# A change to a kernel

A Trainium2 kernel in raw Bass. Each change is traced through the code before it is run; then its result is given, and at the end why.

## The inputs

From the reference program:

~~~python
kernel_name = 'mk_perceiver_d1_seqx_r4_82c844'
~~~

The reference program's inputs, by name, type and shape:

~~~text
x: float32 [1, 256, 512]
ctx_2048: float32 [1, 4096, 512]
L0_xattn_Wq: float32 [512, 512]
L0_xattn_bq: float32 [512]
L0_xattn_Wkv: float32 [512, 1024]
L0_xattn_bkv: float32 [1024]
L0_xattn_Wp: float32 [512, 512]
L0_xattn_bp: float32 [512]
L0_attn_W_D_Q: float32 [512, 384]
L0_attn_W_U_Q: float32 [384, 2048]
L0_attn_W_Q_R: float32 [384, 1024]
L0_attn_W_D_KV: float32 [512, 128]
L0_attn_W_U_K: float32 [128, 2048]
L0_attn_W_K_R: float32 [512, 1024]
L0_attn_W_U_V: float32 [128, 2048]
L0_attn_W_O: float32 [2048, 512]
L0_ffn_w_gate: float32 [2048, 512]
L0_ffn_w_up: float32 [2048, 512]
L0_ffn_w_down: float32 [512, 2048]
~~~

## The kernel

This version passes the check below. Parts that the changes do not touch are left out, as marked.

~~~python
from contextlib import ExitStack
import math
import numpy as np
import concourse.bass as bass
from concourse import mybir
F32 = mybir.dt.float32
BF16 = mybir.dt.bfloat16
F16 = mybir.dt.float16
I32 = mybir.dt.int32
ALU = mybir.AluOpType
ACT = mybir.ActivationFunctionType
AX = mybir.AxisListType.X
P = 128
D = 512
N = 256
QT = N // P
M = 4096
KC = D // P
H, HD = 16, 32
G = 4
HG = H // G
TOK = 512
STEPS = M // TOK
SLOTS = 2 * HG
UNITS = H * QT
SCW = 1024
NCH = M // SCW
MAGIC = 12582912.0
EPS = 1e-5
F16_TOP = 16384.0
TINY = 1e-30
LN255 = math.log(255.0)
BY_DVE = (0,)
NH, DH, DR = 16, 128, 64
DCQ, DCV = 384, 128
QC = DCQ // P
I = 2048
IB = I // P
def build(nc, x, ctxT, wkv, bkvT, wq, bq, wp, bp, wdq, wuq, wqr, wdkv, wuk, wkr, wuv, wo,
          wg, wu, wd, ident, identb, rotate, cosT, sinT, had, out):
    with ExitStack() as es:
        sk_dram = nc.dram_tensor("key_scales", [G, P, P], F32).ap()
        ARENA = 208896 // 4
        arena = es.enter_context(nc.sbuf_tensor("arena", [P, ARENA], F32))
        top = [0]
        def at(off, shape, dt=F32):
            n = int(np.prod(shape)) * (2 if dt in (BF16, F16) else 4)
            ap = arena[:, off // 4:(off + n) // 4]
            if dt != F32:
# ... lines 50 to 55 left out
        def place(nbytes):
            off = top[0]
            top[0] += (nbytes + 31) // 32 * 32
            assert top[0] <= ARENA * 4, top[0]
            return off
# ... lines 61 to 74 left out
        EXTENTS = 2 + STEPS + 2 * (G - 1)
        def small(shape, dt=F32, name=[0]):
            name[0] += 1
            return es.enter_context(nc.sbuf_tensor(f"small{name[0]}", [P] + shape, dt))
# ... lines 79 to 87 left out
        vI = at(o_vi, [2, 32, P], BF16)
        w16 = [[at(o_wkv + 1024 * (2 * v + part), [KC, P], F16) for part in range(2)] for v in range(2)]
        k32 = at(o_k32, [2, TOK])
        kb = at(o_kb, [2, TOK], BF16)
# ... lines 92 to 123 left out
        ebias = small([2])
        rsum = small([UNITS, 2])
        rtot = small([UNITS])
        rinv = small([UNITS])
        ps = es.enter_context(nc.psum_tensor("ps", [P, 8, 512], F32))
        def sem(name):
            return es.enter_context(nc.semaphore(name))
        ld_ctx = [sem(f"ld_ctx{j}") for j in range(STEPS)]
        ld_wkv = [sem("ld_wk"), sem("ld_wv")]
        xm, xr_, xs, xhi, xlo = (sem(n) for n in (
            "absmax_done", "absmax_spread", "split_scale", "high_parts", "low_parts"))
        ld_x, ld_wq, ld_const, ld_bq = sem("ld_x"), sem("ld_wq"), sem("ld_const"), sem("ld_bq")
        ld_skb = [sem(f"ld_skb{b}") for b in range(3)]
# ... lines 137 to 161 left out
        WCH = 2048
# ... lines 163 to 192 left out
        xn3 = pT2.rearrange("p a b c -> p (a b c)").rearrange("p (a b) -> p a b", a=QT)
        assert rest + 24064 <= o_p and o_ctx + 73728 + 8192 <= o_skb
        qbT = at(o_p, [NH, N])
        v2 = at(o_p + 16384, [QT, NH * DH])
# ... lines 197 to 212 left out
        MEAN_AT = (0, 6, 12)
        BF = 92
# ... lines 215 to 230 left out
        def rope_after(n):
            r = n - (UQ0 - 1)
            return r if 0 <= r < NROPE else None
        def rope_raw(r):
            return JOBS[KR0 + r][0]
# ... lines 236 to 245 left out
            eng.sem_inc(done, 1)
        def pairs(dst, w, src, kc, blocks):
            return [(dst[:, b:b + 2, :], [(lambda k, m=m: w(k, m), src, kc) for m in (b, b + 1)])
                    for b in range(0, blocks, 2)]
        def jobs():
            x_of = lambda k: xnT2[:, k, :]
            q_of = lambda k: qccT[:, k, :]
            c_of = lambda k: qccT[:, QC, :]
            col = lambda name: (lambda k, m: mla[name][:, k, m * P:(m + 1) * P])
            out = [(qccT[:, 0:2, :], [(lambda k, m=m: mla["dq"][:, k, m * P:(m + 1) * P], x_of, KC) for m in (0, 1)]),
                   (qccT[:, 2:4, :], [(lambda k: mla["dq"][:, k, 2 * P:3 * P], x_of, KC),
                                      (lambda k: mla["dkv"][:, k, :], x_of, KC)])]
            out += pairs(krT, col("kr"), x_of, KC, NH // 2)
            out += pairs(qrT, col("qr"), q_of, QC, NH // 2)
            out += pairs(kbT, lambda k, m: mla["uk"][:, m * P:(m + 1) * P], c_of, 1, NH)
            out += pairs(qbT, col("uq"), q_of, QC, NH)
            for t in range(QT):
                for c in range(4):
                    out.append((v2[:, t, c * 512:(c + 1) * 512],
                                [(lambda k, t=t: qccT[:, QC, t * P:(t + 1) * P],
                                  lambda k, c=c: mla["uv"][:, c * 512:(c + 1) * 512], 1)]))
            return out
        JOBS = jobs()
        NJ = len(JOBS)
        KR0, QR0, UK0, UQ0, V0 = 2, 6, 10, 18, 26
        NROPE = NH // 2
        need_w = {0: ["dq"], 1: ["dkv"], KR0: ["kr"], QR0: ["qr"], UK0: ["uk"], UQ0: ["uq"], V0: ["uv"]}
        block = es.enter_context(nc.Block())
        SLOT0, SLOT_END = -SLOTS, UNITS + 3
        def tasks(s):
            g = (s + SLOTS) // SLOTS
            i = (s + SLOTS) % SLOTS
            return [(g, 2 * i), (g, 2 * i + 1)] if g < G else []
        def skb_half(h, half):
            return 2 * h + half
        def weights_extent(g, v):
            return v if g == 0 else STEPS + 2 * g + v
        def ctx_extent(j):
            return 2 + j
        def extent(e):
            if 2 <= e < 2 + STEPS:
                tok = slice((e - 2) * TOK, (e - 1) * TOK)
                return stage[(e - 2) % len(stage)], [part[:, :, tok] for part in ctx16]
            return wstage[e % 2], w16[e % 2]
        def weights_due(s):
            g, i = (s + SLOTS) // SLOTS, (s + SLOTS) % SLOTS
            if i == SLOTS // 2 - 2 and 1 <= g < G:
                return weights_extent(g, 1)
            if i == SLOTS - 2 and g + 1 < G:
                return weights_extent(g + 1, 0)
            return None
        @block.sync
        def _(sp):
            sp.dma_start(x_sb, x.rearrange("(t p) d -> p t d", p=P)).then_inc(ld_x, 16)
            sp.dma_start(id32[:, :], ident).then_inc(ld_const, 16)
            sp.dma_start(idb[:, :], identb).then_inc(ld_const, 16)
            sp.dma_start(bkv_sb[:, :], bkvT).then_inc(ld_const, 16)
# ... lines 303 to 305 left out
            for j in range(STEPS):
                if j == 1:
                    sp.dma_start(wq_sb, wq).then_inc(ld_wq, 16)
                if j >= len(stage):
                    sp.wait_ge(xlo, ctx_extent(j - len(stage)) + 1)
                sp.dma_start(stage[j % len(stage)],
                             ctxT.rearrange("(k p) t -> p k t", p=P)[:, :, j * TOK:(j + 1) * TOK]
                             ).then_inc(ld_ctx[j], 16)
            for g in range(G):
# ... lines 315 to 322 left out
                for hh in range(HG):
                    for half in range(2):
                        n = skb_half(HG * g + hh, half)
                        if n == 0:
                            sp.wait_ge(xlo, ctx_extent(STEPS))
                        if n >= 3:
                            h3, f3 = (n - 3) // 2, (n - 3) % 2
                            sp.wait_ge(scu, NCH * (2 * h3 + 1) + 2 * f3 + 2)
                        src = sk_dram[g].rearrange("(h t) p -> h (t p)", h=HG)[
                            hh:hh + 1, half * (M // 2):(half + 1) * (M // 2)]
                        sp.dma_start(skb[:, n % 3], src.partition_broadcast(P)).then_inc(ld_skb[n % 3], 16)
                    if hh == 1 and g + 1 < G:
                        sp.wait_ge(vproj, STEPS * (g + 1))
                        sp.wait_ge(vtr, NCH * (g + 1))
                        sp.dma_start(wstage[1], wkv[:, g + 1, 1]).then_inc(ld_wkv[1], 16)
            sp.wait_ge(vproj, STEPS * G)
            sp.wait_ge(vint, NCH * G)
            for name, src in (("dq", wdq), ("dkv", wdkv), ("kr", wkr), ("qr", wqr), ("uk", wuk), ("uq", wuq), ("uv", wuv)):
                sp.dma_start(mla[name], src).then_inc(ld_a[name], 16)
            sp.wait_ge(pj, UQ0)
            sp.dma_start(wg32, wg).then_inc(ld_g, 16)
            sp.wait_ge(pj, NJ)
            sp.wait_ge(rpu, NROPE)
            sp.dma_start(wo_sb, wo).then_inc(ld_wo, 16)
            sp.dma_start(wu32, wu).then_inc(ld_u, 16)
            for k in range(4):
                sp.wait_ge(tern, 3 * (KC if k < 3 else KC + 2))
                sp.dma_start(wd32[k], wd[:, k]).then_inc(ld_d[k], 16)
            for t in range(QT):
                sp.wait_ge(fin, t + 1)
                sp.dma_start(out.rearrange("(t p) d -> t p d", p=P)[t], x1[:, t, :]).then_inc(st_out, 16)
            sp.wait_ge(st_out, 16 * QT)
        def proj_bank(n):
            return 4 if n < 2 * STEPS and n % 2 else 7
        def turn_bank(n):
            return 3 if n < STEPS and n % 2 else 5
        def p_bank(u, q):
            return 5 if u >= UNITS - SLOTS and q % 2 else 4
        @block.tensor
        def _(pe):
            pe.wait_ge(ld_const, 48)
            read = {}
            def free(bank):
                if bank in read:
                    pe.wait_ge(*read[bank])
            def turn_latents():
                for t in range(QT):
                    pe.wait_ge(s_xn, t + 1)
                    for k in range(KC):
                        last = pe.transpose(ps[:, t, k * P:(k + 1) * P], xn[:, t, k * P:(k + 1) * P], id32[:, :])
                    last.then_inc(s_xnT, 1)
            def project_queries():
                pe.wait_ge(ld_wq, 16)
                pe.wait_ge(s_xnTe, QT)
                for t in range(QT):
                    for k in range(KC):
                        last = pe.matmul(ps[:, t, :], xnT[:, k, t * P:(t + 1) * P], wq_sb[:, k, :],
                                         start=(k == 0), stop=(k == KC - 1))
                    last.then_inc(s_q, 1)
            def turn_queries():
                pe.wait_ge(s_qb, QT)
                pe.wait_ge(xs, ctx_extent(STEPS))
                for t in range(QT):
                    for g in range(G):
                        last = pe.transpose(ps[:, 2, :].bitcast(BF16)[:, (t * G + g) * P:(t * G + g + 1) * P],
                                            qb[:, t, g * P:(g + 1) * P], idb[:, :])
                last.then_inc(s_qT, 1)
            def project(g, t, ks):
                v, j = t // STEPS, t % STEPS
                n = g * 2 * STEPS + t
                bank = proj_bank(n)
                if ks[0] == 0:
                    if g == 0 and not v:
                        pe.wait_ge(xlo, ctx_extent(j) + 1)
                    if j == 0 and g:
                        pe.wait_ge(xlo, weights_extent(g, v) + 1)
                    free(bank)
                tok = slice(j * TOK, (j + 1) * TOK)
                for k in ks:
                    for i, (wpart, cpart) in enumerate(((0, 0), (0, 1), (1, 0))):
                        last = pe.matmul(ps[:, bank, :], w16[v][wpart][:, k, :], ctx16[cpart][:, k, tok],
                                         start=(k == 0 and i == 0), stop=(k == KC - 1 and i == 2))
                if ks[-1] == KC - 1:
                    last.then_inc(vproj if v else kproj, 1)
                    read[bank] = (vevac if v else kevac, g * STEPS + j + 1)
            def spread_max(e):
                if e is None:
                    return
                pe.wait_ge(xm, e + 1)
                if e < 2 + STEPS:
                    if e:
                        pe.wait_ge(xs, e)
                    dst = ps[:, 2, 0:P]
                else:
                    free(6)
                    dst = ps[:, 6, 0:P]
                    read[6] = (xs, e + 1)
                pe.matmul(dst, xmax[:, e:e + 1].broadcast_to([P, P]), id32[:, :], start=True,
                          stop=True).then_inc(xr_, 1)
            def spread_ctx(j):
                if j < STEPS:
                    spread_max(ctx_extent(j))
            def turn_keys(g, j):
                if not 0 <= j < STEPS:
                    return
                n = g * STEPS + j
                bank = turn_bank(n)
                pe.wait_ge(kevac, n + 1)
                free(bank)
                for b in range(4):
                    last = pe.transpose(ps[:, bank, b * P:(b + 1) * P], k32[:, n % 2, b * P:(b + 1) * P], id32[:, :])
                last.then_inc(kx, 1)
                read[bank] = (kxu, n + 1)
            def turn_back(g, j):
                if not 0 <= j < STEPS:
                    return
                free(6)
                n = g * STEPS + j
                pe.wait_ge(kbr, n + 1)
                for b in range(4):
                    last = pe.transpose(ps[:, 6, :].bitcast(BF16)[:, b * P:(b + 1) * P],
                                        kb[:, n % 2, b * P:(b + 1) * P], idb[:, :])
                last.then_inc(kbt, 1)
                read[6] = (kbe, n + 1)
            def turn_scales(g, t):
                if t == STEPS + 3:
                    free(6)
                    pe.wait_ge(kxu, (g + 1) * STEPS)
                    pe.transpose(ps[:, 6, 0:P], skall[:, :], id32[:, :]).then_inc(skt, 1)
                    read[6] = (sktE, g + 1)
            def scores(u, c):
                h, t = u // QT, u % QT
                g, r = h // HG, 32 * (h % HG)
                n = u * NCH + c
                if u == 0 and c == 0:
                    pe.wait_ge(s_qTe, 1)
                if n >= 2:
                    pe.wait_ge(scu, n - 1)
                elif n == 1:
                    free(3)
                if c == 0:
                    pe.wait_ge(kbe, (g + 1) * STEPS)
                for b in range(2):
                    last = pe.matmul(ps[:, 2 * (n % 2) + b, :], qT[r:r + HD, g, t * P:(t + 1) * P],
                                     kT[r:r + HD, g % 2, c * SCW + b * 512:c * SCW + (b + 1) * 512],
                                     start=True, stop=True)
                last.then_inc(scs, 1)
            def turn_p(u, q):
                if q == 0:
                    pe.wait_ge(pr, u + 1)
                bank = p_bank(u, q)
                free(bank)
                for b in range(8):
                    last = pe.transpose(ps[:, bank, :].bitcast(BF16)[:, b * P:(b + 1) * P],
                                        p_int[:, (8 * q + b) * P:(8 * q + b + 1) * P], idb[:, :])
                last.then_inc(tp, 1)
                read[bank] = (tdve, u + 1) if q in BY_DVE else (tact, 3 * u + q)
            def values(u):
                h = u // QT
                g, r = h // HG, 32 * (h % HG)
                free(6)
                pe.wait_ge(tdve, u + 1)
                pe.wait_ge(tact, 3 * u + 3)
                pe.wait_ge(vst, NCH * (g + 1))
                for b in range(32):
                    last = pe.matmul(ps[:, 6, 0:HD], pT[:, b, :], vI[:, g % 2, b, r:r + HD],
                                     start=(b == 0), stop=(b == 31))
                last.then_inc(pv, 1)
                read[6] = (pvu, u + 1)
            def turn_values(g, c):
                free(6)
                pe.wait_ge(vint, NCH * g + c + 1)
                for b in range(8):
                    last = pe.transpose(ps[:, 6, :].bitcast(BF16)[:, b * P:(b + 1) * P],
                                        vb[:, c % 2, b * P:(b + 1) * P], idb[:, :])
                last.then_inc(vtr, 1)
                read[6] = (vst, NCH * g + c + 1)
            for e in (0, 1, ctx_extent(0)):
                spread_max(e)
            for s in range(SLOT0, SLOT_END):
                todo = tasks(s)
                now = 0 <= s < UNITS
                late = 0 <= s - 2 < UNITS
                if todo:
                    (g, t0), (_, t1) = todo
                    if g == 0:
                        spread_ctx(t1)
                    turn_keys(g, t0 - 1)
                if now:
                    scores(s, 0)
                if 0 <= s - 3 < UNITS:
                    values(s - 3)
                if todo:
                    project(g, t0, [0])
                if late:
                    turn_p(s - 2, 0)
                if todo:
                    project(g, t0, [1])
                if now:
                    scores(s, 1)
                if todo:
                    project(g, t0, [2, 3])
                if late:
                    turn_p(s - 2, 1)
                if s == SLOT0:
                    turn_latents()
                if now and s % SLOTS < 2:
                    turn_values(s // SLOTS, 2 * (s % SLOTS))
                if todo:
                    turn_back(g, t0 - 2)
                    turn_scales(g, t0)
                if now:
                    scores(s, 2)
                if todo:
                    project(g, t1, [0])
                if late:
                    turn_p(s - 2, 2)
                if todo:
                    if g == 0:
                        spread_ctx(t1 + 1)
                    turn_keys(g, t0)
                    spread_max(weights_due(s - 1))
                    project(g, t1, [1])
                if now:
                    scores(s, 3)
                if todo:
                    project(g, t1, [2, 3])
                if late:
                    turn_p(s - 2, 3)
                if s == SLOT0:
                    project_queries()
                if s == SLOT0 + 3:
                    turn_queries()
                if todo:
                    turn_back(g, t0 - 1)
                    turn_scales(g, t1)
                if now and s % SLOTS < 2:
                    turn_values(s // SLOTS, 2 * (s % SLOTS) + 1)
            for t in range(QT):
                pe.wait_ge(pvu, UNITS)
                for g in range(G):
                    last = pe.transpose(ps[:, t, g * P:(g + 1) * P], o_all[:, t, g * P:(g + 1) * P], id32[:, :])
                last.then_inc(oxt, 1)
            pe.wait_ge(wpp, G)
            for t in range(QT):
                pe.wait_ge(oxe, t + 1)
                for g in range(G):
                    last = pe.matmul(ps[:, 2 + t, :], oTx[:, g, t * P:(t + 1) * P], wp_sb[:, g, :],
                                     start=(g == 0), stop=(g == G - 1))
                last.then_inc(oxp, 1)
            for t in range(QT):
                pe.wait_ge(s_xn, QT + t + 1)
                for k in range(KC):
                    last = pe.transpose(ps[:, 4 + t, k * P:(k + 1) * P], xn2[:, t, k * P:(k + 1) * P], id32[:, :])
                last.then_inc(s_xnT, 1)
            pe.wait_ge(s_xnTe, 2 * QT)
            pe.wait_ge(ld_rope, 48)
            for n, (dst, products) in enumerate(JOBS):
                for name in need_w.get(n, []):
                    pe.wait_ge(ld_a[name], 16)
                if n == QR0:
                    pe.wait_ge(pja, 1)
                    pe.wait_ge(pjd, 1)
                if n >= 6:
                    pe.wait_ge(pjd if n % 2 else pja, (n - 6) // 2 + 1)
                width = 512 // len(products)
                for b, (lhs, rhs, kc) in enumerate(products):
# ... lines 590 to 594 left out
                if r is not None:
                    pe.wait_ge(pjd if r % 2 else pja, (KR0 + r) // 2 + 1)
                    if r >= 2:
                        pe.wait_ge(rpu, r - 1)
# ... lines 599 to 638 left out
            def project2(h):
                pe.wait_ge(as2, h + 1)
                if h == 0:
                    pe.wait_ge(ld_wo, 16)
                for t in range(QT):
                    pe.matmul(ps[:, 6 + t, :], oT2[:, h, t * P:(t + 1) * P], wo_sb[:, h, :],
                              start=(h == 0), stop=(h == NH - 1)).then_inc(wo2, 1)
# ... lines 646 to 672 left out
            def hadamard(n):
                pe.wait_ge(ue, n + 1)
                if n >= 2:
                    pe.wait_ge(ye, n - 1)
                for b in range(4):
                    last = pe.matmul(ps[:, 6 + n % 2, b * P:(b + 1) * P], uT[:, n % 2, b, :], had_sb,
                                     start=True, stop=True)
                last.then_inc(hp, 1)
# ... lines 681 to 715 left out
        def _(dve):
            linked = [0]
            def link(ins):
                linked[0] += 1
                ins.then_inc(chain, 1)
                dve.wait_ge(chain, linked[0])
            def round_to(dst, src, mark):
                dve.tensor_scalar(dst, src, MAGIC, -MAGIC, ALU.add, ALU.add).then_inc(mark, 1)
            def layernorm(src, dst, n):
# ... lines 725 to 730 left out
                for t in range(QT):
                    dve.tensor_scalar(dst[:, t, :], src[:, t, :], mv[:, t, 0:1], rstd[:, t:t + 1],
                                      ALU.subtract, ALU.mult).then_inc(s_xn, 1)
            def round_queries():
                dve.wait_ge(ld_bq, 16)
                for t in range(QT):
                    hs = slice(t * H, (t + 1) * H)
                    dve.wait_ge(s_q, t + 1)
                    link(dve.tensor_tensor(q32[:, t, :], ps[:, t, :], bq_sb, ALU.add))
                    link(dve.tensor_scalar(q32[:, t, :], q32[:, t, :], HD ** -0.5, None, ALU.mult))
                    heads = q32[:, t, :].rearrange("p (h d) -> p h d", h=H)
                    link(dve.tensor_reduce(qmax[:, hs], heads, AX, ALU.max, apply_absolute_value=True))
                    link(dve.tensor_scalar(sq[:, hs], qmax[:, hs], 1.0 / 127.0, 1e-8, ALU.mult, ALU.max))
                    link(dve.reciprocal(qinv[:, hs], sq[:, hs]))
                    link(dve.tensor_scalar(nsq[:, hs], sq[:, hs], -1.0, None, ALU.mult))
                    link(dve.tensor_tensor(heads, heads, qinv[:, hs].unsqueeze(2).broadcast_to([P, H, HD]),
                                           ALU.mult))
                    round_to(qb[:, t, :], q32[:, t, :], s_qb)
            def turned_keys(n):
                return ps[:, turn_bank(n), :].rearrange("p (a d) -> p a d", d=HD)
            def scale_place(j):
                return skall[:, :].rearrange("p (h t) -> p t h", h=HG)[:, 4 * j:4 * j + 4, :]
            def key_max(g, j):
                if not 0 <= j < STEPS:
                    return
                n = g * STEPS + j
                dve.wait_ge(kx, n + 1)
                if j == 0 and g:
                    dve.wait_ge(skt, g)
                dve.tensor_reduce(scale_place(j), turned_keys(n), AX, ALU.max,
                                  apply_absolute_value=True).then_inc(kmax, 1)
            def key_scale(g, j):
                if not 0 <= j < STEPS:
                    return
                dve.wait_ge(kmax, g * STEPS + j + 1)
                dve.tensor_scalar(scale_place(j), scale_place(j), 1.0 / 127.0, 1e-8, ALU.mult,
                                  ALU.max).then_inc(kscale, 1)
            def key_inverse(g, j):
                if not 0 <= j < STEPS:
                    return
                dve.wait_ge(kscale, g * STEPS + j + 1)
                dve.reciprocal(kinv[:, :].rearrange("p (t h) -> p t h", t=4), scale_place(j)).then_inc(kinvs, 1)
            def key_units(g, j):
                if not 0 <= j < STEPS:
                    return
                n = g * STEPS + j
                dve.wait_ge(kinvs, n + 1)
                dve.tensor_tensor(k32[:, n % 2, :].rearrange("p (a d) -> p a d", d=HD), turned_keys(n),
                                  kinv[:, :].unsqueeze(2).broadcast_to([P, H, HD]), ALU.mult).then_inc(kxu, 1)
            def max_values(g, j):
                if not 0 <= j < STEPS:
                    return
                dve.wait_ge(vevac, g * STEPS + j + 1)
                link(dve.tensor_reduce(vmax[:, j:j + 1], v32[:, j * TOK:(j + 1) * TOK], AX, ALU.max,
                                       apply_absolute_value=True))
                if j == STEPS - 1:
                    link(dve.tensor_reduce(sv[:, g:g + 1], vmax[:, :], AX, ALU.max))
                    link(dve.tensor_scalar(sv[:, g:g + 1], sv[:, g:g + 1], 1.0 / 127.0, 1e-8, ALU.mult, ALU.max))
                    dve.reciprocal(vinv[:, g:g + 1], sv[:, g:g + 1]).then_inc(vscale, 1)
            def scale_scores(u, c):
                h, n = u // QT, u * NCH + c
                half = skb_half(h, c // 2)
                dve.wait_ge(ld_skb[half % 3], 16 * (half // 3 + 1))
                dve.wait_ge(scs, n + 1)
                if c == 0 and u >= 2:
                    dve.wait_ge(pr, u - 1)
                if c == 0 and u < 2:
                    dve.wait_ge(s_qT, 1)
                a = (c % 2) * SCW
                dve.tensor_tensor_reduce(
                    sc[:, u % 2, c * SCW:(c + 1) * SCW],
                    ps[:, 2 * (n % 2):2 * (n % 2) + 2, :].rearrange("p a b -> p (a b)"),
                    skb[:, half % 3, a:a + SCW], 1.0, -3.0e38, ALU.mult, ALU.max,
                    smax[:, u % 2, c:c + 1]).then_inc(scu, 1)
            def score_max(u):
                dve.wait_ge(scu, (u + 1) * NCH)
                dve.tensor_reduce(mfin[:, u % 2:u % 2 + 1], smax[:, u % 2, :], AX, ALU.max).then_inc(mf, 1)
            def exp_bias(u):
                i = (u % QT) * H + u // QT
                dve.wait_ge(mf, u + 1)
                if u >= 2:
                    dve.wait_ge(ex, 2 * (u - 1))
                dve.tensor_scalar(ebias[:, u % 2:u % 2 + 1], mfin[:, u % 2:u % 2 + 1], nsq[:, i:i + 1], LN255,
                                  ALU.mult, ALU.add).then_inc(eb, 1)
            def exp_sum(u):
                dve.tensor_tensor(rtot[:, u:u + 1], rsum[:, u, 0:1], rsum[:, u, 1:2], ALU.add).then_inc(rt, 1)
            def out_scale(u):
                dve.wait_ge(rt, u + 1)
                dve.reciprocal(rinv[:, u:u + 1], rtot[:, u:u + 1]).then_inc(ri, 1)
            def round_p(u):
                dve.wait_ge(ex, 2 * u + 2)
                if u:
                    dve.wait_ge(tp, 4 * u)
                round_to(p_int, sc[:, u % 2, :], pr)
            def store_pT(u, q):
                n = 4 * u + q
                dve.wait_ge(tp, n + 1)
                if u:
                    dve.wait_ge(pv, u)
                dve.tensor_copy(pT[:, 8 * q:8 * q + 8, :].rearrange("p a b -> p (a b)").bitcast(I32),
                                ps[:, p_bank(u, q), :].bitcast(I32)).then_inc(tdve, 1)
            def store_out(u):
                h, t = u // QT, u % QT
                dve.wait_ge(ri, u + 1)
                dve.wait_ge(pv, u + 1)
                dve.tensor_scalar(o_all[:, t, h * HD:(h + 1) * HD], ps[:, 6, 0:HD], rinv[:, u:u + 1], None,
                                  ALU.mult).then_inc(pvu, 1)
            def absmax(e):
                if 2 <= e < 2 + STEPS:
                    dve.wait_ge(ld_ctx[e - 2], 16)
                elif e < 2:
                    dve.wait_ge(ld_wkv[e], 16)
                else:
                    dve.wait_ge(ld_wkv[e % 2], 16 * ((e - STEPS) // 2 + 1))
                dve.tensor_reduce(xmax[:, e:e + 1], extent(e)[0].rearrange("p a b -> p (a b)"), AX, ALU.max,
                                  apply_absolute_value=True).then_inc(xm, 1)
            def split_scale(e):
                src = ps[:, 2 if e < 2 + STEPS else 6, 0:P]
                dve.wait_ge(xr_, e + 1)
                link(dve.tensor_reduce(xunit[:, e:e + 1], src, AX, ALU.max))
                link(dve.tensor_scalar(xunit[:, e:e + 1], xunit[:, e:e + 1], TINY, 1.0 / F16_TOP, ALU.max, ALU.mult))
                ins = dve.reciprocal(xscale[:, e:e + 1], xunit[:, e:e + 1])
                if 2 <= e < 2 + STEPS:
                    ins = dve.tensor_scalar(unscale[:, 0:2, e - 2], xunit[:, 0:2], xunit[:, e:e + 1], None, ALU.mult)
                elif e >= 2:
                    row = (e - STEPS) % 4
                    ins = dve.tensor_scalar(unscale[:, row, :], xunit[:, 2:2 + STEPS], xunit[:, e:e + 1], None, ALU.mult)
                ins.then_inc(xs, 1)
            def low_part(e):
                src, (high, low) = extent(e)
                dve.wait_ge(xhi, e + 1)
                dve.scalar_tensor_tensor(low, src, xscale[:, e:e + 1], high, ALU.mult, ALU.subtract).then_inc(xlo, 1)
            def split_ctx(j):
                if j < STEPS:
                    split_scale(ctx_extent(j))
                    if j + 1 < STEPS:
                        absmax(ctx_extent(j + 1))
                    low_part(ctx_extent(j))
            absmax(0)
            absmax(1)
            dve.wait_ge(ld_x, 16)
            layernorm(x_sb, xn, 0)
            absmax(ctx_extent(0))
            split_scale(0)
            split_scale(1)
            low_part(0)
            split_ctx(0)
            low_part(1)
            for s in range(SLOT0, SLOT_END):
                todo = tasks(s)
                now = 0 <= s < UNITS
                late = 0 <= s - 2 < UNITS
                g, t0 = todo[0] if todo else (0, 99)
                if todo and g == 0:
                    split_ctx(t0 + 1)
                key_max(g, t0 - 1)
                if now:
                    scale_scores(s, 0)
                key_scale(g, t0 - 1)
                if 0 <= s - 3 < UNITS:
                    store_out(s - 3)
                if late:
                    store_pT(s - 2, 0)
                key_inverse(g, t0 - 1)
                if now:
                    scale_scores(s, 1)
                key_units(g, t0 - 1)
                max_values(g, t0 - 1 - STEPS)
                if todo and g == 0:
                    split_ctx(t0 + 2)
                if weights_due(s - 1) is not None:
                    split_scale(weights_due(s - 1))
                if now:
                    scale_scores(s, 2)
                key_max(g, t0)
                if now:
                    scale_scores(s, 3)
                key_scale(g, t0)
                if now:
                    score_max(s)
                key_inverse(g, t0)
                if now:
                    exp_bias(s)
                key_units(g, t0)
                if weights_due(s - 1) is not None:
                    low_part(weights_due(s - 1))
                if weights_due(s) is not None:
                    absmax(weights_due(s))
                if 0 <= s - 1 < UNITS:
                    round_p(s - 1)
                    exp_sum(s - 1)
                    out_scale(s - 1)
                max_values(g, t0 - STEPS)
                if t0 == 2 * STEPS - 2:
                    max_values(g, STEPS - 1)
                if s == SLOT0 + 2:
                    round_queries()
            dve.wait_ge(ld_wp, 32)
            dve.wait_ge(ld_xr, 16)
            for g in range(G):
                dve.tensor_scalar(wp_sb[:, g, :], wp_sb[:, g, :], sv[:, g:g + 1], None, ALU.mult).then_inc(wpp, 1)
            for t in range(QT):
                link(dve.tensor_tensor(xr[:, t, :], xr[:, t, :], bp_sb, ALU.add))
            for t in range(QT):
                dve.wait_ge(oxp, t + 1)
                link(dve.tensor_tensor(x1[:, t, :], ps[:, 2 + t, :], xr[:, t, :], ALU.add))
            layernorm(x1, xn2, 1)
            dve.memset(ones, 1.0).then_inc(ones_s, 1)
            def rope(r):
                raw = rope_raw(r)
                dve.wait_ge(rp, r + 1)
                link(dve.tensor_tensor(rtmp, ps[:, 6 + r % 2, :].rearrange("p (a b) -> p a b", a=2),
                                       sin_sb.unsqueeze(1).broadcast_to([P, 2, N]), ALU.mult))
                link(dve.tensor_tensor(raw, raw, cos_sb.unsqueeze(1).broadcast_to([P, 2, N]), ALU.mult))
                link(dve.tensor_tensor(raw, raw, rtmp, ALU.add))
                dve.sem_inc(rpu, 1)
            for n in range(NJ):
                dst, products = JOBS[n]
                if n % 2:
                    dve.wait_ge(pj, n + 1)
                    if len(products) == 2:
                        dve.tensor_copy(dst, ps[:, n % 6, :].rearrange("p (a b) -> p a b", a=2)).then_inc(pjd, 1)
                    else:
                        dve.tensor_copy(dst, ps[:, n % 6, :]).then_inc(pjd, 1)
                if n == UQ0 - 1:
# ... lines 956 to 958 left out
            def ternary(i):
# ... lines 960 to 968 left out
                elif step == 1:
                    dve.tensor_scalar(w, w, MAGIC + 1.0, MAGIC - 1.0, ALU.min, ALU.max).then_inc(tern, 1)
                else:
                    dve.tensor_scalar((wgb, wub)[a][k], w, -MAGIC, None, ALU.add).then_inc(tern, 1)
            def mean_of(a, total):
                link(dve.tensor_scalar(wmean[:, a:a + 1], total, 1.0 / (I * D), EPS, ALU.mult, ALU.max))
                link(dve.reciprocal(winv[:, a:a + 1], wmean[:, a:a + 1]))
# ... lines 976 to 1010 left out
            def scales_of(c):
                link(dve.tensor_scalar(amax[:, c], amax[:, c], EPS, 1.0 / 128.0, ALU.max, ALU.mult))
                link(dve.reciprocal(ascale[:, c], amax[:, c]))
            def to_units(src, t):
                return dve.tensor_scalar(src, src, ascale[:, t:t + 1], MAGIC, ALU.mult, ALU.add)
            def clip(dst, src):
                return dve.tensor_scalar(dst, src, MAGIC + 127.0, -MAGIC, ALU.min, ALU.add)
# ... lines 1018 to 1036 left out
            def gated(n):
                t, c = n // 4, n % 4
                dve.wait_ge(ga, n + 1)
                dve.scalar_tensor_tensor(tt[0][:, t, c * 512:(c + 1) * 512], ps[:, 4 + n % 4, :],
                                         deq[:, 1, t:t + 1], sil[:, n % 4, :], ALU.mult, ALU.mult).then_inc(gd, 1)
# ... lines 1042 to 1046 left out
            for t in range(QT):
# ... lines 1048 to 1050 left out
                link(to_units(y_sb[:, t, :], t))
                for half in range(2):
                    part = slice(half * I // 2, (half + 1) * I // 2)
                    clip(ti[:, t, part], y_sb[:, t, part]).then_inc(tis, 1)
                link(dve.tensor_scalar(deq[:, 2, t:t + 1], amax[:, t:t + 1], wmean[:, 2:3], None, ALU.mult))
            for t in range(QT):
                dve.wait_ge(dn, t + 1)
                dve.scalar_tensor_tensor(x1[:, t, :], ps[:, 2 + t, :], deq[:, 2, t:t + 1], x1[:, t, :],
                                         ALU.mult, ALU.add).then_inc(fin, 1)
        @block.gpsimd
        def _(pool):
            def round_keys(g, j):
                if not 0 <= j < STEPS:
                    return
                n = g * STEPS + j
                k = k32[:, n % 2, :]
                pool.wait_ge(kxu, n + 1)
                pool.tensor_scalar(k, k, 1.0, MAGIC, ALU.mult, ALU.add).then_inc(kunit, 1)
                pool.wait_ge(kunit, n + 1)
                if n >= 2:
                    pool.wait_ge(kbt, n - 1)
                pool.tensor_scalar(kb[:, n % 2, :], k, 1.0, -MAGIC, ALU.mult, ALU.add).then_inc(kbr, 1)
            def round_values(g, c):
                n = NCH * g + c
                v = v32[:, c * SCW:(c + 1) * SCW]
                pool.wait_ge(vscale, g + 1)
                pool.tensor_scalar(v, v, vinv[:, g:g + 1], MAGIC, ALU.mult, ALU.add).then_inc(vunit, 1)
                pool.wait_ge(vunit, n + 1)
                if n >= 2:
                    pool.wait_ge(vtr, n - 1)
                pool.tensor_scalar(vb[:, c % 2, :], v, 1.0, -MAGIC, ALU.mult, ALU.add).then_inc(vint, 1)
            for s in range(SLOT0, SLOT_END):
                todo = tasks(s)
                if 0 <= s < UNITS and s % SLOTS == 0:
                    for c in range(3):
                        round_values(s // SLOTS, c)
                if todo:
                    round_keys(todo[0][0], todo[0][1] - 1)
                    round_keys(todo[0][0], todo[0][1])
                if 0 <= s < UNITS and s % SLOTS == 0:
                    round_values(s // SLOTS, 3)
            pool.wait_ge(wdsc, 1)
            for k in range(5):
                if k < 4:
                    pool.tensor_scalar(wd32[k], wd32[k], winv[:, 2:3], MAGIC, ALU.mult, ALU.add).then_inc(wdch, 1)
                if k:
                    pool.wait_ge(wdclip, k)
                    pool.wait_ge(tern, 3 * (KC + (3 if k < 3 else 4)))
                    pool.tensor_scalar(wdb[k - 1], wd32[k - 1], 1.0, -MAGIC, ALU.mult, ALU.add).then_inc(wdr, 1)
            for t in range(QT):
                pool.wait_ge(gd, 4 * t + 4)
                butterflies(pool, t, slice(BF, P), bfp, fwp)
        @block.scalar
        def _(act):
            def std(n):
                act.wait_ge(s_var, n + 1)
                act.activation(rstd[:, :], rstd[:, :], ACT.Sqrt).then_inc(s_std, 1)
            def store_latents():
                for t in range(QT):
                    act.wait_ge(s_xnT, t + 1)
                    act.activation(xnT[:, :, t * P:(t + 1) * P], ps[:, t, :].rearrange("p (k a) -> p k a", k=KC),
                                   ACT.Copy).then_inc(s_xnTe, 1)
            def store_queries():
                act.wait_ge(s_qT, 1)
                act.activation(qT.rearrange("p g (t a) -> p g t a", t=QT),
                               ps[:, 2, :].bitcast(BF16).rearrange("p (t g a) -> p g t a", t=QT, g=G),
                               ACT.Copy).then_inc(s_qTe, 1)
            def store_projection(g, t):
                j = t % STEPS
                n = g * STEPS + j
                bank = proj_bank(g * 2 * STEPS + t)
                if t < STEPS:
                    act.wait_ge(kproj, n + 1)
                    if n >= 2:
                        act.wait_ge(kbr, n - 1)
                    act.activation(k32[:, n % 2, :], ps[:, bank, :], ACT.Identity,
                                   scale=unscale[:, 2 * (g % 2), j:j + 1], bias=bkv_sb[:, g:g + 1]).then_inc(kevac, 1)
                else:
                    act.wait_ge(vproj, n + 1)
                    if g and j == 0:
                        act.wait_ge(vint, NCH * g)
                    act.activation(v32[:, j * TOK:(j + 1) * TOK], ps[:, bank, :], ACT.Identity,
                                   scale=unscale[:, 2 * (g % 2) + 1, j:j + 1],
                                   bias=bkv_sb[:, G + g:G + g + 1]).then_inc(vevac, 1)
            def store_keys(g, t):
                if 2 <= t <= STEPS + 1:
                    act.wait_ge(kbt, g * STEPS + t - 1)
                    if g >= 2 and t == 2:
                        act.wait_ge(scs, NCH * SLOTS * (g - 1))
                    act.activation(kT[:, g % 2, (t - 2) * TOK:(t - 1) * TOK],
                                   ps[:, 6, :].bitcast(BF16)[:, 0:TOK], ACT.Copy).then_inc(kbe, 1)
                if t == STEPS + 3:
                    act.wait_ge(skt, g + 1)
                    if g:
                        act.wait_ge(st_sk, 16 * g)
                    act.activation(skT[:, :], ps[:, 6, 0:P], ACT.Copy).then_inc(sktE, 1)
            def exponentials(u, half):
                i = (u % QT) * H + u // QT
                act.wait_ge(eb, u + 1)
                part = sc[:, u % 2, half * (M // 2):(half + 1) * (M // 2)]
                act.activation(part, part, ACT.Exp, bias=ebias[:, u % 2:u % 2 + 1],
                               scale=sq[:, i:i + 1], accum_out=rsum[:, u, half:half + 1]).then_inc(ex, 1)
            def store_pT(u, q):
                act.wait_ge(tp, 4 * u + q + 1)
                if u:
                    act.wait_ge(pv, u)
                act.activation(pT[:, 8 * q:8 * q + 8, :].rearrange("p a b -> p (a b)"),
                               ps[:, p_bank(u, q), :].bitcast(BF16), ACT.Copy).then_inc(tact, 1)
            def store_values(g, c):
                act.wait_ge(vtr, NCH * g + c + 1)
                if g >= 2 and c == 0:
                    act.wait_ge(pv, SLOTS * (g - 1))
                act.activation(vI[:, g % 2, 8 * c:8 * c + 8, :].rearrange("p a b -> p (a b)"),
                               ps[:, 6, :].bitcast(BF16), ACT.Copy).then_inc(vst, 1)
            def high_part(e):
                src, (high, low) = extent(e)
                act.wait_ge(xs, e + 1)
                act.activation(high, src, ACT.Copy, scale=xscale[:, e:e + 1]).then_inc(xhi, 1)
            def high_ctx(j):
                if j < STEPS:
                    high_part(ctx_extent(j))
            std(0)
            for e in (0, 1, ctx_extent(0)):
                high_part(e)
            for s in range(SLOT0, SLOT_END):
                todo = tasks(s)
                if todo and todo[0][0] == 0:
                    high_ctx(todo[1][1])
                now = 0 <= s < UNITS
                late = 0 <= s - 2 < UNITS
                if 0 <= s - 1 < UNITS:
                    exponentials(s - 1, 0)
                if todo:
                    store_projection(*todo[0])
                if late:
                    store_pT(s - 2, 1)
                if s == SLOT0:
                    store_latents()
                if 0 <= s - 1 < UNITS:
                    exponentials(s - 1, 1)
                if now and s % SLOTS < 2:
                    store_values(s // SLOTS, 2 * (s % SLOTS))
                if todo:
                    store_keys(*todo[0])
                if late:
                    store_pT(s - 2, 2)
                if weights_due(s - 1) is not None:
                    high_part(weights_due(s - 1))
                if todo and todo[0][0] == 0:
                    high_ctx(todo[1][1] + 1)
                if todo:
                    store_projection(*todo[1])
                if late:
                    store_pT(s - 2, 3)
                if s == SLOT0 + 3:
                    store_queries()
                if todo:
                    store_keys(*todo[1])
                if now and s % SLOTS < 2:
                    store_values(s // SLOTS, 2 * (s % SLOTS) + 1)
            act.wait_ge(scu, UNITS * NCH)
            act.dma_start(xr, x.rearrange("(t p) d -> p t d", p=P)).then_inc(ld_xr, 16)
            act.dma_start(wp_sb, wp).then_inc(ld_wp, 16)
            act.dma_start(bp_sb, bp.partition_broadcast(P)).then_inc(ld_wp, 16)
            act.dma_start(cos_sb, cosT).then_inc(ld_rope, 16)
            act.dma_start(sin_sb, sinT).then_inc(ld_rope, 16)
            act.wait_ge(pr, UNITS)
            act.dma_start(rot_sb, rotate).then_inc(ld_rope, 16)
            act.dma_start(had_sb, had).then_inc(ld_const, 16)
            for t in range(QT):
                act.wait_ge(oxt, t + 1)
                act.activation(oTx[:, :, t * P:(t + 1) * P], ps[:, t, :].rearrange("p (k a) -> p k a", k=G),
                               ACT.Copy).then_inc(oxe, 1)
            std(1)
            for t in range(QT):
                act.wait_ge(s_xnT, QT + t + 1)
                act.activation(xnT2[:, :, t * P:(t + 1) * P], ps[:, 4 + t, :].rearrange("p (k a) -> p k a", k=KC),
                               ACT.Copy).then_inc(s_xnTe, 1)
            def abs_sum(w, column):
                if column:
                    act.wait_ge(wgs, column)
                act.activation(junk, w, ACT.Abs, accum_out=wsum[:, column:column + 1]).then_inc(wgs, 1)
            for n in range(0, NJ, 2):
                dst, products = JOBS[n]
                act.wait_ge(pj, n + 1)
                if len(products) == 2:
                    act.activation(dst, ps[:, n % 6, :].rearrange("p (a b) -> p a b", a=2), ACT.Copy).then_inc(pja, 1)
                else:
                    act.activation(dst, ps[:, n % 6, :], ACT.Copy).then_inc(pja, 1)
                if n in (V0 - 2, V0):
# ... lines 1241 to 1280 left out
            def store_y(n):
                act.wait_ge(hp, n + 1)
                act.activation(y_sb[:, n // 4, (n % 4) * 512:(n % 4 + 1) * 512], ps[:, 6 + n % 2, :], ACT.Copy,
                               scale=I ** -0.5).then_inc(ye, 1)
# ... lines 1285 to 1299 left out
def constants():
# ... lines 1301 to 1306 left out
    for m in range(P):
        if m % DR < DR // 2:
            rotate[m + DR // 2, m] = -1.0
        else:
            rotate[m - DR // 2, m] = 1.0
    had = np.ones((1, 1), f)
# ... lines 1313 to 1316 left out
def kernel(x, ctx_2048, L0_xattn_Wq, L0_xattn_bq, L0_xattn_Wkv, L0_xattn_bkv, L0_xattn_Wp, L0_xattn_bp,
# ... lines 1318 to 1322 left out
    def rows(w):
        w = np.asarray(w)
        return np.ascontiguousarray(w.reshape(-1, P, w.shape[-1]).transpose(1, 0, 2))
# ... lines 1326 to 1339 left out
    for name, a in arrays.items():
        a = np.ascontiguousarray(a)
        fed["in_" + name] = a
        ins[name] = nc.dram_tensor("in_" + name, a.shape, mybir.dt.from_np(a.dtype), kind="ExternalInput").ap()
    out = nc.dram_tensor("out_y", (N, D), F32, kind="ExternalOutput").ap()
# ... lines 1345 to 1348 left out
~~~

## The check

Each version is built for the chip and then run in the instruction-level simulator with its race detector on. The run must end, and the outputs must be finite and agree with the reference within bounds. A version can fail by a data race, a semaphore race, a deadlock, NaN or inf, wrong values, a read of memory that it has not written, or a refusal by the build. The simulator fills memory that was never written with NaN and refuses most reads of bytes that still belong to an earlier tile. The race detector takes semaphore waits and drains, with what follows from them, as order. Queue order serves between TensorE's matmuls and transposes, except in the row-tile case below; on another engine it does not order a compute instruction's write after an earlier compute instruction's read, whatever the distance. It also counts as data races, when nothing orders them, two engines on one PSUM bank and 32-partition quadrant, reads included; two matmuls from different row tiles of one tiling mode into one bank and quadrant; and two Pool instructions in which different Q7 cores both read or both write the same 16 partitions, the cores being counted from each operand's start partition. A wait on an engine's compute instruction covers its earlier compute instructions. Most reads of SBUF or PSUM bytes last written under another tensor's name are refused, padding included.

## Change 1, to the kernel above

~~~diff
--- before.py
+++ after.py
@@ -271,7 +271,9 @@
         NROPE = NH // 2
         need_w = {0: ["dq"], 1: ["dkv"], KR0: ["kr"], QR0: ["qr"], UK0: ["uk"], UQ0: ["uq"], V0: ["uv"]}
         block = es.enter_context(nc.Block())
-        SLOT0, SLOT_END = -SLOTS, UNITS + 3
+        SLOT_END = UNITS + 3
+        V_LAG = 3
+        PRE = STEPS + V_LAG
         def tasks(s):
             g = (s + SLOTS) // SLOTS
             i = (s + SLOTS) % SLOTS
@@ -353,7 +355,7 @@
                 sp.dma_start(out.rearrange("(t p) d -> t p d", p=P)[t], x1[:, t, :]).then_inc(st_out, 16)
             sp.wait_ge(st_out, 16 * QT)
         def proj_bank(n):
-            return 4 if n < 2 * STEPS and n % 2 else 7
+            return 4 if STEPS <= n < 2 * STEPS else 7
         def turn_bank(n):
             return 3 if n < STEPS and n % 2 else 5
         def p_bank(u, q):
@@ -499,14 +501,27 @@
                 read[6] = (vst, NCH * g + c + 1)
             for e in (0, 1, ctx_extent(0)):
                 spread_max(e)
-            for s in range(SLOT0, SLOT_END):
+            for i in range(PRE):
+                spread_ctx(i + 1)
+                turn_keys(0, i - 1)
+                if i < STEPS:
+                    project(0, i, range(KC))
+                if i == 0:
+                    turn_latents()
+                    project_queries()
+                turn_back(0, i - 2)
+                if i >= V_LAG:
+                    project(0, STEPS + i - V_LAG, range(KC))
+                if i == STEPS + 1:
+                    turn_scales(0, STEPS + 3)
+                    turn_queries()
+            spread_max(weights_extent(1, 0))
+            for s in range(SLOT_END):
                 todo = tasks(s)
                 now = 0 <= s < UNITS
                 late = 0 <= s - 2 < UNITS
                 if todo:
                     (g, t0), (_, t1) = todo
-                    if g == 0:
-                        spread_ctx(t1)
                     turn_keys(g, t0 - 1)
                 if now:
                     scores(s, 0)
@@ -524,8 +539,6 @@
                     project(g, t0, [2, 3])
                 if late:
                     turn_p(s - 2, 1)
-                if s == SLOT0:
-                    turn_latents()
                 if now and s % SLOTS < 2:
                     turn_values(s // SLOTS, 2 * (s % SLOTS))
                 if todo:
@@ -538,8 +551,6 @@
                 if late:
                     turn_p(s - 2, 2)
                 if todo:
-                    if g == 0:
-                        spread_ctx(t1 + 1)
                     turn_keys(g, t0)
                     spread_max(weights_due(s - 1))
                     project(g, t1, [1])
@@ -549,10 +560,6 @@
                     project(g, t1, [2, 3])
                 if late:
                     turn_p(s - 2, 3)
-                if s == SLOT0:
-                    project_queries()
-                if s == SLOT0 + 3:
-                    turn_queries()
                 if todo:
                     turn_back(g, t0 - 1)
                     turn_scales(g, t1)
@@ -876,13 +883,22 @@
             low_part(0)
             split_ctx(0)
             low_part(1)
-            for s in range(SLOT0, SLOT_END):
+            for i in range(PRE + 1):
+                split_ctx(i + 1)
+                for part in (key_max, key_scale, key_inverse, key_units):
+                    part(0, i - 1)
+                if i == STEPS + 1:
+                    round_queries()
+                max_values(0, i - V_LAG - 1)
+                if i == PRE - 1:
+                    absmax(weights_extent(1, 0))
+            split_scale(weights_extent(1, 0))
+            low_part(weights_extent(1, 0))
+            for s in range(SLOT_END):
                 todo = tasks(s)
                 now = 0 <= s < UNITS
                 late = 0 <= s - 2 < UNITS
                 g, t0 = todo[0] if todo else (0, 99)
-                if todo and g == 0:
-                    split_ctx(t0 + 1)
                 key_max(g, t0 - 1)
                 if now:
                     scale_scores(s, 0)
@@ -896,8 +912,6 @@
                     scale_scores(s, 1)
                 key_units(g, t0 - 1)
                 max_values(g, t0 - 1 - STEPS)
-                if todo and g == 0:
-                    split_ctx(t0 + 2)
                 if weights_due(s - 1) is not None:
                     split_scale(weights_due(s - 1))
                 if now:
@@ -923,8 +937,6 @@
                 max_values(g, t0 - STEPS)
                 if t0 == 2 * STEPS - 2:
                     max_values(g, STEPS - 1)
-                if s == SLOT0 + 2:
-                    round_queries()
             dve.wait_ge(ld_wp, 32)
             dve.wait_ge(ld_xr, 16)
             for g in range(G):
@@ -1079,7 +1091,9 @@
                 if n >= 2:
                     pool.wait_ge(vtr, n - 1)
                 pool.tensor_scalar(vb[:, c % 2, :], v, 1.0, -MAGIC, ALU.mult, ALU.add).then_inc(vint, 1)
-            for s in range(SLOT0, SLOT_END):
+            for j in range(STEPS):
+                round_keys(0, j)
+            for s in range(SLOT_END):
                 todo = tasks(s)
                 if 0 <= s < UNITS and s % SLOTS == 0:
                     for c in range(3):
@@ -1172,10 +1186,22 @@
             std(0)
             for e in (0, 1, ctx_extent(0)):
                 high_part(e)
-            for s in range(SLOT0, SLOT_END):
+            for i in range(PRE):
+                high_ctx(i + 1)
+                if i < STEPS:
+                    store_projection(0, i)
+                if i == 0:
+                    store_latents()
+                if i <= STEPS + 1:
+                    store_keys(0, i)
+                if i >= V_LAG:
+                    store_projection(0, STEPS + i - V_LAG)
+                if i == STEPS + 1:
+                    store_keys(0, STEPS + 3)
+                    store_queries()
+            high_part(weights_extent(1, 0))
+            for s in range(SLOT_END):
                 todo = tasks(s)
-                if todo and todo[0][0] == 0:
-                    high_ctx(todo[1][1])
                 now = 0 <= s < UNITS
                 late = 0 <= s - 2 < UNITS
                 if 0 <= s - 1 < UNITS:
@@ -1184,8 +1210,6 @@
                     store_projection(*todo[0])
                 if late:
                     store_pT(s - 2, 1)
-                if s == SLOT0:
-                    store_latents()
                 if 0 <= s - 1 < UNITS:
                     exponentials(s - 1, 1)
                 if now and s % SLOTS < 2:
@@ -1196,14 +1220,10 @@
                     store_pT(s - 2, 2)
                 if weights_due(s - 1) is not None:
                     high_part(weights_due(s - 1))
-                if todo and todo[0][0] == 0:
-                    high_ctx(todo[1][1] + 1)
                 if todo:
                     store_projection(*todo[1])
                 if late:
                     store_pT(s - 2, 3)
-                if s == SLOT0 + 3:
-                    store_queries()
                 if todo:
                     store_keys(*todo[1])
                 if now and s % SLOTS < 2:
~~~

### Trace

1. The hunks, in order.
 - Setup: `SLOT0` goes; `V_LAG = 3` and `PRE = 11` come.
 - `proj_bank`: projections n=8..15 use bank 4, the others bank 7.
 - PE: group 0 and the query work move into a prologue of i=0..10, followed by `spread_max(weights_extent(1, 0))`. The main loop starts at s=0.
 - DVE: a prologue of i=0..11 takes splits, key steps, `round_queries`, value maxima and extent 10.
 - Pool: `round_keys(0, j)` for j=0..7 precedes the loop.
 - ACT: a prologue of i=0..10 takes high parts, evacuations, key stores and query stores, then `high_part(10)`.

2. Banks. Keys j write bank 7, and `free(7)` waits `kevac` ≥ j. Values j have n=8+j in bank 4, and `free(4)` waits `vevac` ≥ j. ACT calls the same `proj_bank`, so it reads the bank PE wrote. Group 1 starts at n=16 in bank 7 behind `(kevac, 8)`, and `turn_p(0,0)` takes bank 4 behind `(vevac, 8)`. The two streams never share a bank in group 0.

3. Does a value projection start before its operands exist? For g=0 and v=1, `project` has no `xlo` wait. Value j=0 runs at i=3, after `project(0,3)` waited `xlo` ≥ 6. Low parts are issued 0, 2, 1, 3, 4, ..., so six increments cover w16[1] and tokens 0..3. At i=10, j=7 follows the wait of `project(0,7)` for 10, which covers extent 9. Closed by `pe.wait_ge(xlo, ctx_extent(j) + 1)` on the same queue.

4. First trip, as a cycle hunt. Before its loop DVE does `split_ctx(0)`, including `absmax(3)`, so `xm` reaches 4 and `xs` reaches 3. PE `spread_ctx(1)` needs exactly those. DVE `split_scale(3)` then gives `xs` = 4, and ACT `high_ctx(1)` proceeds. PE `project(0,0)` needs `xlo` ≥ 3, already due from `low_part(1)`. ACT `store_projection(0,0)` needs `kproj` 1 and then runs `store_latents`. PE `turn_latents` comes after that projection, and `project_queries` waits `s_xnTe` ≥ 2, supplied there. `ld_wq` is issued at j=1 with no wait on later work. No cycle.

5. Middle trip, i=5.
 - PE: `spread_ctx(6)` needs `xm` 9 and `xs` 8, from `split_ctx(5)` on DVE trip 4. `turn_keys(0,4)` needs `kevac` 5 from ACT trip 4, and bank 5 was released by `kxu` 3.
 - `project(0,5)` needs `kevac` 5 and `xlo` 8.
 - ACT `store_projection(0,5)` needs `kbr` 4. Pool key 3 needs `kxu` 4 (DVE trip 4) and `kbt` 2 (PE `turn_back(0,1)`, trip 3).
 - PE `turn_back(0,3)` needs `kbr` 4 and `kbe` 3 for bank 6; ACT supplied the third key store on trip 4.
 - ACT `store_keys(0,5)` needs `kbt` 4, which that turn gives. PE then projects value 2 and ACT stores it.
 - DVE trip 5 does key 4 and `max_values(0,1)`, which needs `vevac` 2 from ACT trip 4.
 Every dependency points to the same trip in matching order, or to an earlier one.

6. End trips. At i=8 the last keys turn in bank 3. At i=9 PE does `turn_back(0,7)`, value 6, `turn_scales(0,11)` and `turn_queries`. ACT has `store_keys(0,9)`, value 6, `store_keys(0,11)` and `store_queries`. The scale transpose waits `kbe` 8 and `kxu` 8, both available. `turn_queries` waits `s_qb` 2 from DVE trip 9, whose earlier `max_values(0,5)` needs only `vevac` 6. Bank 2's last reduction is covered by `xs` ≥ 10. At i=10 value 7 goes through, and DVE trip 11 does `max_values(0,7)`, raising `vscale` to 1.

7. Extent 10. `absmax(10)` waits `ld_wkv[0]` ≥ 32. Its DMA lies in the left-out sync lines, so only the producers can be followed: the `kproj`, `xlo` and `sktE` counts of group 0 are all reachable by PE and ACT trip 9 without DVE passing trip 10. PE then waits `xm` 11 and `sktE` 1 for bank 6, DVE `split_scale(10)` waits `xr_` 11, ACT waits `xs` 11, and `low_part(10)` waits `xhi` 11. Its write of w16[0] comes after the group-0 matmuls, since the spreading matmul follows them on TensorE; the Trainium skill's tensor engine page has matmuls completing in program order. At s=0, `weights_due(-1)` has i=7 and returns None, so nothing repeats. `project(1,0)` needs `xlo` 11, the exact total.

8. Reused SBUF in the key chain. ACT rewrites k32[i%2] after `kbr` ≥ i-1, which follows Pool's in-place rounding and, through `kxu` and `kx`, the PE read. Is `kinv` overwritten under the previous `key_units`? `key_inverse` waits `kscale`, raised by `key_scale`, which waited `kmax` from an instruction issued after those units. A DVE completion wait covers its predecessors, so the write is ordered. Pool's kb slots wait `kbt` ≥ n-1.

9. Handover to scores. `scores(0,0)` waits `s_qTe`, covering DVE reads of banks 0 and 1 through `s_qb` and ACT's read of bank 2. Chunk 1 also uses bank 3 behind `(kxu, 8)`. At s=0 `round_values(0,2)` needs `vtr` 1, which `turn_values(0,0)` supplies before any wait on chunk 3. `vscale` is already due. `key_max(1,0)` waits `skt` 1, protecting skall.

10. Arena overlap is the real question. v32 is now written from i=3, while `round_queries` and the qb transposes wait until i=9. Formerly they came before value evacuation. If q32 or qb shared v32's bytes this would race. The definitions are left out. The printed guard for query storage is in `scale_scores`: `if c == 0 and u < 2: dve.wait_ge(s_qT, 1)`, directly before `sc` is written. That points to `sc` as the overlay, and `sc` is still untouched until s=0. The stage buffers share skb by the look of `sp.wait_ge(xlo, ctx_extent(STEPS))`, whose count of 10 covers the final low part. An skb load can now precede `turn_queries`; no printed line puts query data there. Neither suspicion gains support.

11. Names and coverage. Every printed `SLOT0` use is replaced. `range(KC)` works with `ks[0]` and `ks[-1]`. Group 0 gets eight key and eight value projections, eight key stores, one scale turn and eight maxima, and unscale[:,0:2,j] is written before `xs` passes j+3, which ACT's earlier `high_ctx(j+1)` requires (for j=7, `high_ctx(7)` already required `xs` 10). Numerics are unchanged.

12. The forecast is a pass. The riskiest new access is the early v32 evacuation while query data is live; the `s_qT` guard on `sc` locates the overlay elsewhere, though the layout itself is unseen. For the unguarded value matmuls, the key projection's `xlo` wait closes the order. If the forecast fails, a data race on overlaid arena bytes is the likeliest form.

Verdict before the run: it passes the check (chance of passing: 80 in 100).

### Result

The version failed with a data race.

~~~text
RaceCondition: Single-core race (core 0)
WRITE(arena) without proper synchronization with prior op READ(arena) which is Activation instruction #40, but this WRITE is only synchronized with Activation instructions through #39.
Prior Instruction I-7632 : ACT Activation wait:S[split_scale]>=11 out=[dt.float16@arena_set+94208:[[104448, 128], [1, 512]]] in=[dt.float32@arena_set+49664:[[52224, 128], [1, 512]], 0, dt.float32@small13_set+10:[[16, 128], [1, 1]], 0] func=ActivationFunctionType.Copy  update:S[high_parts]++1
Current Instruction I-7305 :  PL TensorScalarPtr wait:S[v_units]>=1 out=[dt.bfloat16@arena_set+99328:[[104448, 128], [1, 1024]]] in=[dt.float32@arena_set+16384:[[52224, 128], [1, 1024]], 1, -12582912] op0=AluOpType.mult reverse0=False op1=AluOpType.add reverse1=False apply_transpose=False is_tensor_scalar_addr=False is_scalar_tensor_tensor=False is_tensor_tensor_scan=False negate_second_output=False  update:S[v_rounded]++1
~~~

## Trying a fix

The prior read is ACT's `high_part(10)`: it waits split_scale >= 11 and reads 512 F32 from 49664, bytes 198656 to 200704. The current write is Pool's `vb[:, 0]` for c=0, 1024 BF16 from 99328: the same bytes, so `wstage[0]` lies under `vb`. `round_values` waits only `vscale`. Before the change, DVE ran `low_part(10)`, behind `xhi` 11, ahead of `max_values(0, 7)`, so `vscale` 1 covered both reads. The new prologue runs `max_values(0, 7)` in trip i=11, then `split_scale` and `low_part`; `vscale` covers ACT only to `vevac` 8. The repair must put `vscale` after both reads of `wstage[0]`. Restoring that order on DVE also mends `low_part`'s own read; later groups keep it in the slot loop.

~~~diff
--- before.py
+++ after.py
@@ -884,5 +884,5 @@
             split_ctx(0)
             low_part(1)
-            for i in range(PRE + 1):
+            for i in range(PRE):
                 split_ctx(i + 1)
                 for part in (key_max, key_scale, key_inverse, key_units):
@@ -895,4 +895,5 @@
             split_scale(weights_extent(1, 0))
             low_part(weights_extent(1, 0))
+            max_values(0, STEPS - 1)
             for s in range(SLOT_END):
                 todo = tasks(s)
~~~

`vscale` 1 now follows the wait on `xhi` 11 and `low_part(10)` itself, so Pool's first `vb` write is ordered after both reads. The dropped trip i=11 held only `max_values(0, 7)`, which runs afterwards. No cycle arises: PE spreads extent 10 and ACT runs `high_part(10)` without needing `vscale`, and `vevac` 8 comes earlier on ACT. The remaining risk is another overlay in left-out lines that this race hid. Chance of passing: 86 in 100.

The patched version passed the check.

The run confirms that `vscale` raised after `low_part(10)` orders both reads; the patched version was not run on a chip. It cures the fault, but the first in-place `v32` rounding loses its overlap with that split. "`round_values` waits only `vscale`" is false: it also waits `vunit`. "The repair must put `vscale` after both reads" is too strong: Pool could wait `xlo` >= 11 before writing `vb`.

## Why change 1 failed

The deciding rule comes from the code and from the Trainium skill's architecture overview page: engines run in parallel, and only semaphores order them. Before the change, the wait on `vscale` inherited the wait on `xhi` from DVE's slot -1. A chip would be exposed too. Pool could overwrite the float32 weights while ACT or DVE still splits them, giving wrong group 1 key weights (not run).

The trace in hindsight. Step 9 is where it went wrong. It called `vscale` "already due" and asked only whether Pool could proceed, not what that wait no longer covered. Step 7 followed extent 10 into `w16[0]` but never asked who next overwrites its source `wstage[0]`. Step 10 raised arena overlap but looked only at query storage, v32, `sc`, the context stage buffers and `skb`.

The printed sync code gave the clue: `sp.wait_ge(vtr, NCH * (g + 1))` stands directly before the DMA into `wstage[1]`. A weight load that waits for value transposes suggests that staging shares bytes with `vb`. Comparing the DVE order before and after would then have shown the lost cover.

Step 6 also errs: on trip 9 `round_queries` precedes `max_values(0, 5)`; the earlier call is `max_values(0, 4)`. That slip does not alter the progress argument.

To carry over. When a change reorders instructions on one engine, list for each semaphore they raise which earlier reads and writes its wait used to cover. Check the reads against every buffer that the waiter then writes, and the writes against every buffer that it then reads or writes; in PSUM, check both, reads against reads included, against whatever the waiter, if another engine, then accesses in the same bank and 32-partition quadrant. An otherwise unexplained wait before a load, such as `vtr` before `wstage[1]`, is a clue to shared bytes.
